# A change to a kernel

A Trainium2 kernel in raw Bass. Each change is traced through the code before it is run; then its result is given, and at the end why.

## The inputs

From the reference program:

~~~python
kernel_name = 'mk_gnn_preln_d1_gnn_r8_884bc8'
~~~

The reference program's inputs, by name, type and shape:

~~~text
x: float32 [12500, 128]
src: int32 [400000]
dst: int32 [400000]
edge_attr_32: float32 [400000, 32]
edge_weight1: float32 [400000, 1]
node_vec1: float32 [12500, 1]
L0_gnn_w_src: float32 [128, 128]
L0_gnn_b_src: float32 [128]
L0_gnn_w_dst: float32 [128, 128]
L0_gnn_fc_w1: float32 [32, 64]
L0_gnn_fc_b1: float32 [64]
L0_gnn_fc_w2: float32 [64, 64]
L0_gnn_fc_b2: float32 [64]
L0_gnn_fc_w3: float32 [64, 128]
L0_gnn_fc_b3: float32 [128]
L0_gnn_w_sep: float32 [128, 256]
L0_gnn_b_sep: float32 [256]
L0_gnn_alpha_dot: float32 [1, 8, 16]
L0_gnn_w_proj: float32 [128, 128]
L0_gnn_b_proj: float32 [128]
~~~

## The kernel

This version passes the check below. Parts that the changes do not touch are left out, as marked.

~~~python
import concourse.bass as bass
from concourse import mybir
from contextlib import ExitStack
P = 128
N, E, C = 12500, 400000, 128
RAD, FC = 32, 64
H, AH = 8, 16
NB = -(-N // P)
CE = 2 * P
REL_W = CE // 2
ROW_W = REL_W + CE
TE = 2 * CE
SUB = TE // P
NT = -(-E // CE)
G = 16
LAG = 30
NI = -(-(NT + NB - 1) // (2 * G)) * 2 * G
NTILE = NI // 2
NG = NTILE // G
TPAD = NI - NB + 1
EPAD = TPAD * CE
NK = NI // P
# ... lines 23 to 26 left out
AW = H * HV
# ... lines 28 to 34 left out
def need(eng, sem, count):
    if isinstance(count, int) and count <= 0:
        return
    eng.wait_ge(sem, count)
def drive(eng, body, total, unroll):
    last = total // unroll - 1
    for j in range(unroll):
        body(0, j)
    with eng.Fori(1, last) as g:
        for j in range(unroll):
            body(g, j)
    for i in range(last * unroll, total):
        body(i // unroll, i % unroll)
def stream(eng, step, last=NG + 2):
    for g in range(last):
        for j in range(G):
            step(g, j)
def gnn_kernel(nc, x, src, dst, edge_attr, edge_weight, w_src, b_src, w_dst, fc_w1, fc_b1, fc_w2, fc_b2,
# ... lines 53 to 57 left out
    def sb(name, shape, dt=f32):
        return ctx.enter_context(nc.sbuf_tensor(name, shape, dt))
# ... lines 60 to 69 left out
    src_s = dram("src_s", (TPAD, CE), i32)
    dst_s = dram("dst_s", (TPAD, CE))
    ea_s = dram("ea_s", (TPAD, CE))
# ... lines 73 to 78 left out
    mask_rows = dram("mask_rows", (NI, CE), bf16)
    pen_rows = dram("pen_rows", (NI + 1, CE), bf16)
# ... lines 81 to 83 left out
    with ctx:
# ... lines 85 to 93 left out
        w1 = sb("w1", [P, 2, P])
# ... lines 95 to 110 left out
        z_ps = ctx.enter_context(nc.psum_tensor("z_ps", [P, 2, 512], f32))
        xT_ps = ctx.enter_context(nc.psum_tensor("xT_ps", [P, 512], f32))
        a_ps = ctx.enter_context(nc.psum_tensor("a_ps", [P, 512], f32))
        v_ps = ctx.enter_context(nc.psum_tensor("v_ps", [P, 512], f32))
        sc_ps = ctx.enter_context(nc.psum_tensor("sc_ps", [P, 512], f32))
        rad_ps = ctx.enter_context(nc.psum_tensor("rad_ps", [P, 2, 512], f32))
        PS = [z_ps[:, 0]] + [v[:, :] for v in (xT_ps, a_ps, v_ps, sc_ps)] + [z_ps[:, 1], rad_ps[:, 0], rad_ps[:, 1]]
# ... lines 118 to 127 left out
        firsts = node_stage.enter_context(nc.sbuf_tensor("firsts", [1, NT - 1], f32))
        s_est = node_stage.enter_context(nc.semaphore("edges_stored"))
        tail = N - (NB - 1) * P
        with ExitStack() as part, nc.Block() as block:
            def tb(name, shape, dt=f32):
                return part.enter_context(nc.sbuf_tensor(name, shape, dt))
            def ts(name):
                return part.enter_context(nc.semaphore(name))
# ... lines 136 to 146 left out
            def _(sp):
                sp.dma_start(dst_in[:, :], dst.rearrange("(p j) -> p j", p=P)).then_inc(s_ein, 16)
                sp.dma_start(firsts_in[:, :], bass.AP(tensor=dst.tensor, offset=dst.offset + CE, ap=[[0, 1], [CE, NT - 1]]),
# ... lines 150 to 205 left out
        with ExitStack() as part, nc.Block() as block:
            def tb(name, shape, dt=f32):
                return part.enter_context(nc.sbuf_tensor(name, shape, dt))
            def ts(name):
                return part.enter_context(nc.semaphore(name))
# ... lines 211 to 229 left out
            for n in range(2):
                for moving in (False, True):
                    tag = f"{n}{int(moving)}"
                    n_digit = 4 if n == 0 else 2
                    loops.append((n, moving, n_digit, n_digit + (5 if moving else 1),
                                  ts("free" + tag), ts("loaded" + tag), ts("vector" + tag), ts("product" + tag),
# ... lines 236 to 368 left out
        with ExitStack() as part, nc.Block() as block:
            def tb(name, shape, dt=f32):
                return part.enter_context(nc.sbuf_tensor(name, shape, dt))
            def ts(name):
                return part.enter_context(nc.semaphore(name))
            S = 7
# ... lines 375 to 405 left out
            src_g = tb("src_g", [P, 2, CE], i32)
            ea_g = tb("ea_g", [P, 2, CE])
            drow = tb("drow", [P, 2, CE + 1])
            chg = tb("chg", [P, 2, CE])
            rel = tb("rel", [P, 2, CE])
            inside = tb("inside", [P, 2, CE])
            src_f = tb("src_f", [P, 2, CE])
            pen = tb("pen", [P, 2, CE], bf16)
            mask = tb("mask", [P, 2, CE], bf16)
            rel_b = tb("rel_b", [P, 2, CE], bf16)
            idx_t = tb("idx_t", [P, 2, CE], i32)
# ... lines 417 to 444 left out
            def _(sp):
                sp.wait_ge(s_wz, 1)
                loads = []
                for i in range(2):
                    cols = slice(FC * i, FC * (i + 1))
                    for r in range(2):
                        loads.append((w1[RAD * (2 * i + r):RAD * (2 * i + r + 1), r, cols], fc_w1))
# ... lines 452 to 500 left out
            def _(pool):
# ... lines 502 to 505 left out
                def gather_rows(k):
# ... lines 507 to 510 left out
                    need(pool, s_row, RS * (k - 1))
                    need(pool, s_out[u], 80 * (k // 2))
                    pool.sem_inc(s_go, 1)
                    at = bass.IndirectOffsetOnAxis(ap=chunk_c[:, k:k + 1], axis=0)
                    pool.indirect_dma_start(drow[:, u, 1:CE + 1], None, dst_s, at).then_inc(s_dg[u], 16)
# ... lines 516 to 522 left out
            def _(dve):
                for t in (w1, w2, adot):
# ... lines 525 to 535 left out
                for n, (a, z) in enumerate(pieces):
                    last = dve.tensor_scalar(below[:, a:z], PS[4 + n][:, 0:z - a], first_node[:, :], None, ALU.is_lt)
                last.then_inc(s_v, 1)
# ... lines 539 to 560 left out
                dve.tensor_scalar(prev_f[:, :], chunk_f[:, :], float(CE), -1.0, ALU.mult, ALU.add).then_inc(s_ci, 1)
# ... lines 562 to 596 left out
                def steering(n):
# ... lines 598 to 600 left out
                    elif n == 1:
                        dve.wait_ge(s_word, 4)
                        dve.tensor_tensor(moves[:, :, :], moves[:, :, :], weights[:, :, :], ALU.mult).then_inc(s_word, 1)
                    elif n == 2:
                        dve.wait_ge(s_word, 5)
                        dve.tensor_reduce(words[:, :], moves[:, :, :], mybir.AxisListType.X, ALU.add).then_inc(s_word, 1)
                    elif n == 3:
                        dve.wait_ge(s_word, 6)
                        dve.tensor_copy(steer[:, :], words[:, :])
                    elif n == 4:
# ... lines 611 to 613 left out
                        for q in range(4):
                            last = dve.tensor_scalar(adot[:, q, H * q:H * (q + 1)], adot_in[:, :], 0.8, None, ALU.mult)
                        last.then_inc(s_sel, 1)
                def src_rows(b):
                    dve.wait_ge(s_mm, b + 1)
                    need(dve, s_nst[b % S], 32 * (b // S))
# ... lines 620 to 623 left out
                def item_steps(k):
                    u = k % 2
                    b = RS * k
                    d = drow[:, u, 1:CE + 1]
                    need(dve, s_out[u], 80 * (k // 2))
                    need(dve, s_turn, k - 1)
# ... lines 630 to 633 left out
                    dve.tensor_tensor(chg[:, u], d, drow[:, u, 0:CE], ALU.not_equal).then_inc(s_row, 1)
# ... lines 635 to 644 left out
                    dve.tensor_reduce(item_rows[:, 1, k:k + 1], chg[:, u, 1:CE], mybir.AxisListType.X, ALU.add).then_inc(s_row, 1)
# ... lines 646 to 652 left out
                def indices(k):
                    u = k % 2
                    dve.wait_ge(s_turn, k + 1)
                    need(dve, s_out[u], 80 * (k // 2))
                    dve.tensor_copy(idx_t[:, u].rearrange("p (i r) -> p i r", r=2),
                                    turned_ps[u][:, 0:CE].rearrange("p (r i) -> p i r", r=2)).then_inc(s_idxd, 1)
                    dve.tensor_copy(rel_tab[:, CE * k:CE * (k + 1)].rearrange("p (i r) -> p i r", r=2),
                                    turned_ps[u][:, CE:2 * CE].rearrange("p (r i) -> p i r", r=2)).then_inc(s_idxd, 1)
# ... lines 661 to 676 left out
                first, inner = (lines[:, n, 0:NI].rearrange("o (t i) -> o t i", i=2) for n in range(2))
# ... lines 678 to 681 left out
                dve.tensor_tensor(rows_b, by_group(inner[:, :, 0]), by_group(first[:, :, 1]), ALU.add).then_inc(s_pens, 1)
# ... lines 683 to 685 left out
                dve.tensor_tensor(rows_f, rows_b, by_group(first[:, :, 0]), ALU.add).then_inc(s_pens, 1)
# ... lines 687 to 689 left out
            def _(act):
# ... lines 691 to 695 left out
                def norm(b):
                    need(act, s_hT, b - 1)
                    act.activation(h[:, b % 2, :], xs[:, b, :], ACT.Relu, bias=shift[:, b:b + 1], scale=rstd[:, b:b + 1]).then_inc(s_h, 1)
                def copy_hT(b):
                    act.wait_ge(s_hT, b + 1)
                    need(act, s_mm, b - 1)
                    act.activation(hT[:, b % 2, :], PS[b % 2][:, 0:C], ACT.Copy).then_inc(s_hTs, 1)
                def first_part(b):
                    act.wait_ge(s_mm, b + 1)
                    need(act, s_nst[b % S], 32 * (b // S))
# ... lines 706 to 721 left out
            def _(pe):
                pe.wait_ge(s_v, 1)
                for n, (a, z) in enumerate(pieces):
                    last = pe.matmul(PS[4 + n][:, 0:z - a], lhsT=ones[0:1, :], rhs=firsts[:, a:z], start=True, stop=True)
                last.then_inc(s_table, 1)
                pe.wait_ge(s_v, 5)
                for n in range(2):
                    for k in range(NK):
                        last = pe.matmul(PS[3][:, NK * n + k:NK * n + k + 1], lhsT=begun[0:NB, P * k + 1 - n:P * (k + 1) + 1 - n], rhs=ones_b[0:NB, 0:1],
                                         start=True, stop=True)
                last.then_inc(s_table, 1)
# ... lines 733 to 737 left out
                def transpose(b):
                    pe.wait_ge(s_h, b + 1)
                    need(pe, s_hTs, b - 1)
                    pe.transpose(PS[b % 2][:, 0:C], h[:, b % 2, :], ident[:, :]).then_inc(s_hT, 1)
                def product(b):
# ... lines 743 to 746 left out
                    need(pe, s_p1, b - 1)
                    pe.matmul(PS[4 + b % 2][:, 0:C], lhsT=hT[:, b % 2, :], rhs=wnode[:, C:2 * C], start=True, stop=True)
                    pe.matmul(PS[2 + b % 2][:, 0:C], lhsT=hT[:, b % 2, :], rhs=wnode[:, 0:C], start=True, stop=True).then_inc(s_mm, 1)
                def turn(k):
                    u = k % 2
                    need(pe, s_idxd, 2 * (k - 1))
# ... lines 753 to 755 left out
                    for r in range(2):
                        last = pe.transpose(turned_ps[u][:, CE + r * P:CE + (r + 1) * P], rel[:, u, r * P:(r + 1) * P], ident[:, :])
                    last.then_inc(s_turn, 1)
                transpose(0)
                transpose(1)
                for b in range(NB):
                    product(b)
# ... lines 763 to 779 left out
        with ExitStack() as part, nc.Block() as block:
            def tb(name, shape, dt=f32):
                return part.enter_context(nc.sbuf_tensor(name, shape, dt))
            def ts(name):
                return part.enter_context(nc.semaphore(name))
            U, R, V = 4, 4, 32
            KS = 21
            AHEAD = U - 1
            UA = 8
            AHEAD_A = UA - 1
            NPAIR = NTILE // 2
            X1, X2, XF = 2 * AW, 2 * AW + 32, 2 * AW + 64
            attr = tb("attr", [P, UA, P])
# ... lines 793 to 798 left out
            h2 = tb("h2", [P, 2 * CE])
            apart = tb("apart", [P, 4, CE])
# ... lines 801 to 826 left out
            s_attr = [ts(f"attr_in{u}") for u in range(UA // 2)]
# ... lines 828 to 832 left out
            s_z1, s_h1, s_z2, s_h2, s_rad, s_rads = ts("z1_done"), ts("h1_done"), ts("z2_done"), ts("h2_done"), ts("rad_done"), ts("rad_scaled")
            s_hotT, s_D, s_xT, s_msg = ts("hotT_done"), ts("dst_rows_done"), ts("xT_done"), ts("message_done")
            s_a, s_sil, s_al, s_v, s_vout = ts("alpha_in_done"), ts("silu_done"), ts("alpha_done"), ts("values_done"), ts("values_copied")
            s_sc, s_hot, s_wv, s_agg, s_run = ts("scores_done"), ts("hot_done"), ts("weighted"), ts("aggregated"), ts("run_done")
# ... lines 837 to 839 left out
            s_apart = ts("places_apart")
            def there(t):
                return not isinstance(t, int) or 0 <= t < NTILE
            def group(n):
                return not isinstance(n, int) or 0 <= n < NG
            def later(g, j, d):
                return g + (j + d) // G, (j + d) % G
# ... lines 847 to 852 left out
            def _(sp):
                at = {}
                to_come = {}
                def steer_to(g, j):
# ... lines 857 to 863 left out
                    for i in range(2):
# ... lines 865 to 867 left out
                        at["block"] = nc.s_assert_within(sp.snap(at["block"]), 0, NB - 1, skip_runtime_bounds_check_because="there are NB blocks")
# ... lines 869 to 872 left out
                def load_attr(g, j, attr_v):
                    t = G * g + j
                    u = t % UA
                    items = steer_to(g, j)
                    if t >= UA and t % 2 == 0:
                        need(sp, s_z1, (t - UA) // 2 + 1)
                    rows = slice(2 * RAD * (j % 2), 2 * RAD * (j % 2 + 1))
                    for i, (c, b) in enumerate(items):
                        sp.dma_start(attr[rows, 2 * (u // 2) + i], attr_v[bass.ds(c, 1)].rearrange("o f e -> (o f) e")).then_inc(s_attr[u // 2], 16)
                    to_come[t] = [b for c, b in items]
                def load(g, j):
# ... lines 884 to 886 left out
                    need(sp, s_D, t - U + 1)
# ... lines 888 to 890 left out
                    if t % 2 == 0:
                        need(sp, s_rads, k - 1)
                        sp.dma_start(rows_bc[:, k % 2].rearrange("p i w -> p (i w)"),
                                     edge_rows.rearrange("(k i) w -> k (i w)", i=4)[bass.ds(k, 1), :].broadcast_to((P, 4 * ROW_W))).then_inc(s_rows[k % 2], 16)
                def load_masks(n):
                    need(sp, s_soft, KS * n - 1)
# ... lines 897 to 905 left out
                def store(g, j):
                    k = (G * g + j) // 2
                    sp.wait_ge(s_run, 4 * k + 4)
                    sp.dma_start(sums[bass.ds(4 * k, 4)].rearrange("i p c -> p i c"),
                                 run[:, 2 * (k % 2):2 * (k % 2) + 2].rearrange("p n i c -> p (n i) c")).then_inc(s_rst[k % 2], 16)
                def stepper(attr_v):
                    def step(g, j):
                        t = G * g + j
                        if there(t + AHEAD_A):
                            load_attr(*later(g, j, AHEAD_A), attr_v)
                        if there(t + AHEAD):
                            load(*later(g, j, AHEAD))
                        if there(t) and j == 1:
                            if not (isinstance(g, int) and g == 0):
                                sp.wait_ge(s_gath[U - 1], 64 * U * g)
                                sp.dma_start(idx[:, 1], idx_rows[bass.ds(2 * g + 1, 1)].rearrange("o p c -> p (o c)")).then_inc(s_idx[1], 16)
                        if there(t) and j == 9 and group(g + 1):
                            sp.wait_ge(s_gath[U - 1], 64 * U * g + 128)
                            sp.dma_start(idx[:, 0], idx_rows[bass.ds(2 * g + 2, 1)].rearrange("o p c -> p (o c)")).then_inc(s_idx[0], 16)
                        if group(g) and j == 14:
                            load_masks(g)
                        if j % 2 == 0 and there(t - LAG - 1):
                            store(*later(g, j, -LAG - 1))
                    for half in range(2):
                        sp.dma_start(idx[:, half], idx_rows[half]).then_inc(s_idx[half], 16)
                    for j in range(AHEAD_A):
                        load_attr(0, j, attr_v)
                        if j < AHEAD:
                            load(0, j)
                    stream(sp, step)
                flag = sp.value_load(unsorted[0:1, 0:1], min_val=0, max_val=1)
                with sp.If(flag == 0):
                    stepper(attr_t)
                with sp.Else():
                    stepper(attr_t_sorted)
                for r in range(2):
                    sp.wait_ge(s_rst[r], 16 * (NPAIR // 2))
            @block.gpsimd
            def _(pool):
                def gather(g, j):
                    t = G * g + j
                    u = j % U
                    if j % 8 == 0:
                        pool.wait_ge(s_idx[j // 8], 16 * g + 16)
                    need(pool, s_xT, t - U + 1)
                    pool.sem_inc(s_go, 1)
                    for s in range(SUB):
                        at = SUB * (j % 8) + s
                        pool.indirect_dma_start(gath[:, u, s], None, msg_src,
                                                bass.IndirectOffsetOnAxis(ap=idx[:, j // 8, at:at + 1], axis=0)).then_inc(s_gath[u], 16)
                stream(pool, gather, NG)
            @block.vector
            def _(dve):
                def soft(n, j):
                    k = KS * n
                    if j == 1:
                        dve.wait_ge(s_sc, 4 * n + 4)
                        dve.wait_ge(s_pm, 160 * n + 160)
                        need(dve, s_wp, n)
                        dve.scalar_tensor_tensor(shifted[:, :], sc_ps[:, :], score_bias[:, :], mask[:, :], ALU.add, ALU.add).then_inc(s_soft, 1)
# ... lines 966 to 976 stand in the diff
                        dve.tensor_tensor(fwd[:, :], fwd[:, :], bwd[:, :], ALU.max).then_inc(s_soft, 1)
                    elif j == 6:
                        dve.wait_ge(s_x1, n + 1)
                        dve.tensor_copy(ends_h[:, :], rad_ps[0:H, 1, X1:X1 + 2 * G]).then_inc(s_soft, 1)
                        dve.wait_ge(s_soft, k + 7)
                        dve.tensor_tensor_scan(carry[:, 1:G + 1], row_pen[:, 0:G], ends_h[:, 0:G], carry[:, 0:1], ALU.add, ALU.max).then_inc(s_soft, 1)
                        dve.tensor_tensor_scan(carry[:, 18:18 + G][:, ::-1], row_pen[:, G:2 * G][:, ::-1], ends_h[:, G:2 * G][:, ::-1],
                                               -BIG, ALU.add, ALU.max).then_inc(s_soft, 1)
                        dve.wait_ge(s_soft, k + 9)
                        dve.tensor_tensor(drop[:, :], carry[:, 0:1], carry[:, 18:19], ALU.subtract).then_inc(s_soft, 1)
                    elif j == 8:
                        dve.wait_ge(s_soft, k + 10)
                        dve.tensor_scalar(drop[:, :], drop[:, :], 0.0, None, ALU.min).then_inc(s_soft, 1)
                        dve.wait_ge(s_x2, n + 1)
                        dve.tensor_tensor(carried[:, :, :], rad_ps[:, 1, X2:X2 + 2 * G].rearrange("p (w n) -> p w n", n=G),
                                          sel[:, :].unsqueeze(1).broadcast_to((P, 2, G)), ALU.mult).then_inc(s_soft, 1)
                        dve.wait_ge(s_soft, k + 12)
                        dve.tensor_reduce(carry_in[:, :], carried[:, :, :], mybir.AxisListType.X, ALU.add).then_inc(s_soft, 1)
                        dve.tensor_copy(carry[:, 0:1], carry[:, G:G + 1]).then_inc(s_soft, 1)
                    elif j == 9:
                        dve.wait_ge(s_soft, k + 14)
                        dve.tensor_tensor_scan(bwd[:, :], pen[:, 0:TE], fwd[:, :], carry_in[:, 0:1], ALU.add, ALU.max).then_inc(s_soft, 1)
                    elif j == 10:
                        dve.wait_ge(s_soft, k + 15)
                        dve.tensor_tensor_scan(fwd[:, :][:, ::-1], pen[:, 1:TE + 1][:, ::-1], bwd[:, :][:, ::-1], carry_in[:, 1:2],
                                               ALU.add, ALU.max).then_inc(s_soft, 1)
                        dve.wait_ge(s_soft, k + 16)
                        dve.tensor_tensor(shifted[:, :], shifted[:, :], fwd[:, :], ALU.subtract).then_inc(s_soft, 1)
                    elif j == 12:
                        dve.wait_ge(s_exp, n + 1)
                        dve.tensor_scalar(drop[:, :], drop[:, :], -1.0, None, ALU.add).then_inc(s_soft, 1)
                        dve.tensor_scalar(drop_hot[:, :], iota_row[0:H, :], rel_first[:, :], None, ALU.is_equal).then_inc(s_soft, 1)
                        dve.wait_ge(s_soft, k + 18)
                        dve.tensor_scalar(drop_w[:, :], ident[0:H, 0:H], drop[:, :], None, ALU.mult).then_inc(s_soft, 1)
                    elif j == 14:
                        dve.wait_ge(s_fp, n + 1)
                        dve.tensor_scalar(factor[:, :], rad_ps[:, 1, XF:XF + H], 1.0, None, ALU.add).then_inc(s_soft, 1)
                def scale_rad(g, j):
                    t = G * g + j
                    k = t // 2
                    dve.wait_ge(s_rad, k + 1)
                    dve.scalar_tensor_tensor(rads[:, j % 4:j % 4 + 2].rearrange("p n (i e) -> p (n i) e", i=2),
                                             rad_ps[:, :, :].rearrange("p n (i e) -> p (n i) e", i=2), b3[:, :],
                                             rows_bc[:, k % 2, :, REL_W:ROW_W], ALU.add, ALU.mult).then_inc(s_rads, 1)
                def mark(g, j):
                    a = G * g + j
                    u = j % 4
                    if a + LAG - 2 >= NTILE:
                        need(dve, s_agg, a - 2)
                    dve.tensor_tensor(hot[:, u:u + 2].rearrange("p n s q -> p (n s) q"), iota_row[:, :].unsqueeze(1).broadcast_to((P, 2 * SUB, P)),
                                      rel_tab[:, bass.ds(SUB * a, 2 * SUB)].unsqueeze(2).broadcast_to((P, 2 * SUB, P)), ALU.is_equal).then_inc(s_hot, 1)
                def weigh(g, j):
                    a = G * g + j
                    u = j % 4
                    if a + LAG - 1 >= NTILE:
                        need(dve, s_agg, a - 2)
                        if j == 0:
                            dve.wait_ge(s_wT, g + 1)
                    slot = G * (g % 2) + j
                    for n in range(2):
                        at = 32 * ((j + n) % 4) + H * (j // 4)
                        last = dve.tensor_tensor(wval[:, u + n], vals[:, slot + n],
                                                 wT[:, :, at:at + H].unsqueeze(3).broadcast_to((P, SUB, H, HV)), ALU.mult)
                    last.then_inc(s_wv, 1)
                def accumulate(g, j):
                    a = G * g + j
                    r = j % R
                    dve.wait_ge(s_agg, a + 1)
                    if j % 2:
                        need(dve, s_run, 2 * a)
                    before = run[:, (j - 1) % R, 1]
                    if j == 0:
                        dve.wait_ge(s_soft, KS * g + KS)
                        dve.tensor_tensor(rescaled[:, :].rearrange("p (h k) -> p h k", h=H), before.rearrange("p (h k) -> p h k", h=H),
                                          factor[:, :].unsqueeze(2).broadcast_to((P, H, HV)), ALU.mult).then_inc(s_clear, 1)
                        dve.wait_ge(s_clear, g + 2)
                        before = rescaled[:, :]
                    if j % 2 == 0:
                        need(dve, s_rst[r // 2], 16 * (4 * g + j // R))
                    dve.scalar_tensor_tensor(run[:, r, 0], before, keep[:, bass.ds(2 * a, 1)], rad_ps[:, j % 2, 0:AW],
                                             ALU.mult, ALU.add).then_inc(s_run, 1)
                    dve.wait_ge(s_run, 2 * a + 1)
                    dve.scalar_tensor_tensor(run[:, r, 1], run[:, r, 0], keep[:, bass.ds(2 * a + 1, 1)], rad_ps[:, j % 2, AW:2 * AW],
                                             ALU.mult, ALU.add).then_inc(s_run, 1)
                def step(g, j):
# ... lines 1062 to 1084 stand in the diff
                dve.wait_ge(s_clear, 1)
                scale_rad(0, 0)
                stream(dve, step)
            @block.scalar
            def _(act):
                def first(k):
                    act.wait_ge(s_z1, k + 1)
                    act.activation(h1[:, :, :, :].rearrange("p i r e -> p r i e"), z_ps[:, 0, :].rearrange("p (r i e) -> p r i e", r=2, i=2),
                                   ACT.Silu, bias=b1[:, :]).then_inc(s_h1, 1)
# ... lines 1094 to 1106 stand in the diff
                    act.wait_ge(s_v, t + 1)
                    act.activation(vals[:, G * (g % 2) + j, :, :, 0:AH], v_ps[:, :].rearrange("p (s h k) -> p s h k", s=SUB, h=H), ACT.Copy).then_inc(s_vout, 1)
                def step(g, j):
# ... lines 1110 to 1121 stand in the diff
                        act.activation(wT[:, :, :].rearrange("p s n -> p (s n)"), v_ps[:, :], ACT.Copy).then_inc(s_wT, 1)
# ... lines 1123 to 1154 stand in the diff
                    last.then_inc(s_rad, 1)
                def dst_part(g, j):
                    t = G * g + j
                    if j % 2 == 0:
                        pe.wait_ge(s_hotT, t // 2 + 1)
                    for i in range(2):
                        cols = slice(CE * i, CE * (i + 1))
                        for n in range(PARTS):
                            last = pe.matmul(xT_ps[:, cols], lhsT=win[:, j % U, i, n], rhs=hotT[:, j % 4, cols],
                                             start=(i == 0 and n == 0), stop=False, skip_group_check=True)
                    last.then_inc(s_D, 1)
# ... lines 1166 to 1171 stand in the diff
                            s = 2 * i + r
                            last = pe.matmul(rad_ps[:, j % 2, AW * i:AW * (i + 1)], lhsT=hot[:, j % 4, s], rhs=wval[:, j % 4, s].rearrange("p h k -> p (h k)"),
                                             start=(r == 0), stop=(r == 1))
                    last.then_inc(s_agg, 1)
                def scores(g, w):
                    pe.wait_ge(s_al, G * g + 4 * w + 4)
                    if w == 0:
                        need(pe, s_soft, KS * (g - 1) + 1)
                    for a in range(4):
                        last = pe.matmul(sc_ps[32 * a:32 * a + 32, :], lhsT=adot[:, w], rhs=sil[:, (4 * w + a) % 8], start=(w == 0), stop=(w == 3),
                                         tile_position=(0, 32 * a), skip_group_check=True)
                    last.then_inc(s_sc, 1)
                def soft(n, j):
                    if j == 6:
                        pe.wait_ge(s_soft, KS * n + 5)
                        pe.matmul(rad_ps[0:H, 1, X1:X1 + 2 * G], lhsT=head_of[:, :], rhs=ends[:, :], start=True, stop=True).then_inc(s_x1, 1)
                    elif j == 8:
                        pe.wait_ge(s_soft, KS * n + 9)
                        pe.matmul(rad_ps[:, 1, X2:X2 + G], lhsT=head_of_t[:, :], rhs=carry[:, 0:G], start=True, stop=True)
                        pe.matmul(rad_ps[:, 1, X2 + G:X2 + 2 * G], lhsT=head_of_t[:, :], rhs=carry[:, 19:19 + G], start=True, stop=True).then_inc(s_x2, 1)
                    elif j == 12:
                        pe.wait_ge(s_exp, n + 1)
                        need(pe, s_vout, min(G * (n + 1) + j, NTILE))
                        for s in range(SUB):
                            last = pe.transpose(v_ps[:, s * P:(s + 1) * P], shifted[:, s * P:(s + 1) * P], ident[:, :])
                        last.then_inc(s_wp, 1)
                    elif j == 14:
                        pe.wait_ge(s_soft, KS * n + 20)
                        pe.matmul(rad_ps[:, 1, XF:XF + H], lhsT=drop_hot[:, :], rhs=drop_w[:, :], start=True, stop=True).then_inc(s_fp, 1)
                def small_read(n, j):
                    if j in (7, 9, 15):
                        pe.wait_ge(s_soft, KS * n + {7: 7, 9: 12, 15: KS}[j])
                def step(g, j):
# ... lines 1205 to 1217 stand in the diff
                        aggregate(*later(g, j, -LAG))
                    if group(g - 1) and j in (6, 8, 14):
                        soft(g - 1, j)
                    if j % 4 == 0 and there(t - 1):
                        scores(g if j else g - 1, j // 4 - 1 if j else 3)
                    if group(g - 1) and j == 12:
                        soft(g - 1, j)
# ... lines 1225 to 1256 stand in the diff
            def tb(name, shape, dt=f32):
                return part.enter_context(nc.sbuf_tensor(name, shape, dt))
            def ts(name):
                return part.enter_context(nc.semaphore(name))
            S, NP, CH = 7, NB // 2, 14
            tail = N - (NB - 1) * P
            rows_x = tb("rows_x", [P, NB, C])
            agg = tb("agg", [P, S, 2, H, HV])
            den, share = tb("den", [P, S, 2, H]), tb("share", [P, S, 2])
            mean, meanT = tb("mean", [P, S, 2, C]), tb("meanT", [P, S, 2, C])
            bias_in, bias_t, bias_out, shared = tb("bias_in", [P, H, AH]), tb("bias_t", [P, P]), tb("bias_out", [P, C]), tb("shared", [P, 2, 2, C])
            s_in = [ts(f"sums_in{u}") for u in range(S)]
            s_x = [ts(f"rows_in{n}") for n in range(3)]
            s_inv, s_mean, s_xb = ts("reciprocal_steps"), ts("mean_steps"), ts("rows_biased")
            s_T, s_Ts, s_mm, s_fin = ts("meanT_done"), ts("meanT_copied"), ts("projected"), ts("out_ready")
            s_bias, s_bw, s_out = ts("biases_added"), ts("bias_projected"), ts("out_stored")
            def load_x(eng, c):
                if c < NB // CH - 1:
                    eng.dma_start(rows_x[:, CH * c:CH * (c + 1)], x[P * CH * c:P * CH * (c + 1), :].rearrange("(b p) c -> p b c", p=P)).then_inc(s_x[c % 3], 16)
                else:
                    eng.dma_start(rows_x[:, CH * c:NB - 1], x[P * CH * c:P * (NB - 1), :].rearrange("(b p) c -> p b c", p=P)).then_inc(s_x[c % 3], 16)
                    eng.dma_start(rows_x[0:tail, NB - 1], x[P * (NB - 1):N, :]).then_inc(s_x[c % 3], 16)
            def load_sums(eng, q, i):
                u = q % S
                last = eng.value_load(last_item[0:1, 2 * q + i:2 * q + i + 1], min_val=0, max_val=NI - 1)
                need(eng, s_mean, 2 * (q - S + 1))
                eng.dma_start(agg[:, u, i].rearrange("p h k -> p (h k)"), sums[bass.ds(last, 1)].rearrange("o p c -> p (o c)")).then_inc(s_in[u], 16)
            @block.sync
            def _(sp):
                def store(c):
                    sp.wait_ge(s_fin, CH // 2 * (c + 1))
                    if c < NB // CH - 1:
                        sp.dma_start(out[P * CH * c:P * CH * (c + 1), :].rearrange("(b p) c -> p b c", p=P), rows_x[:, CH * c:CH * (c + 1)]).then_inc(s_out, 16)
                    else:
                        sp.dma_start(out[P * CH * c:P * (NB - 1), :].rearrange("(b p) c -> p b c", p=P), rows_x[:, CH * c:NB - 1]).then_inc(s_out, 16)
                        sp.dma_start(out[P * (NB - 1):N, :], rows_x[0:tail, NB - 1]).then_inc(s_out, 16)
                for q in range(NP):
                    load_sums(sp, q, 0)
                    if q == 1:
                        load_x(sp, 0)
                    if q % S == S - 2 and q > S:
                        store(q // S - 1)
                store(NB // CH - 1)
                sp.wait_ge(s_out, 16 * (NB // CH + 1))
            @block.gpsimd
            def _(pool):
                pool.wait_ge(s_bw, 5)
                for q in range(NP):
                    pair = rows_x[:, 2 * q:2 * q + 2]
                    pool.wait_ge(s_mean, 2 * q + 2)
                    pool.tensor_tensor(shared[:, q % 2], bias_out[:, :].unsqueeze(1).broadcast_to((P, 2, C)),
                                       share[:, q % S].unsqueeze(2).broadcast_to((P, 2, C)), ALU.mult).then_inc(s_bias, 1)
                    pool.wait_ge(s_bias, 2 * q + 1)
                    pool.wait_ge(s_xb, q // (CH // 2) + 1)
                    pool.tensor_tensor(pair, pair, shared[:, q % 2], ALU.add).then_inc(s_bias, 1)
            @block.vector
            def _(dve):
                dve.memset(rows_x[:, NB - 1], 0.0).then_inc(s_bw, 1)
                dve.tensor_copy(bias_in[:, :, :], bval[:, :, 1, :]).then_inc(s_bw, 1)
# ... lines 1316 to 1327 left out
                def divide(q):
                    u = q % S
                    dve.wait_ge(s_inv, inverse_at(q))
                    need(dve, s_T, q - S + 1)
                    dve.tensor_tensor(mean[:, u].rearrange("p i (h k) -> p (i h) k", h=H), agg[:, u, :, :, 0:AH].rearrange("p i h k -> p (i h) k"),
                                      den[:, u].rearrange("p i h -> p (i h)").unsqueeze(2).broadcast_to((P, 2 * H, AH)), ALU.mult).then_inc(s_mean, 1)
                    need(dve, s_bias, 2 * (q - S) + 1)
# ... lines 1335 to 1359 left out
            def _(act):
# ... lines 1361 to 1364 left out
                for q in range(NP):
# ... lines 1366 to 1368 left out
                    if q % (CH // 2) == 0 and c < NB // CH:
                        need(act, s_xb, c - 2)
                        load_x(act, c)
                    act.wait_ge(s_T, q + 1)
                    need(act, s_mm, q - S + 1)
                    act.activation(meanT[:, q % S].rearrange("p i c -> p (i c)"), PS[q % 2][:, 0:2 * P], ACT.Copy).then_inc(s_Ts, 1)
            @block.tensor
            def _(pe):
# ... lines 1377 to 1380 left out
                def turn(q):
                    pe.wait_ge(s_mean, 2 * q + 1)
                    need(pe, s_Ts, q if q > 1 else 0)
                    for i in range(2):
                        last = pe.transpose(PS[q % 2][:, i * P:(i + 1) * P], mean[:, q % S, i], ident[:, :])
                    last.then_inc(s_T, 1)
                def project(q):
                    pe.wait_ge(s_Ts, q + 2)
                    need(pe, s_fin, q - 1)
                    for i in range(2):
                        last = pe.matmul(PS[2 + q % 2][:, i * C:(i + 1) * C], lhsT=meanT[:, q % S, i], rhs=wproj[:, :], start=True, stop=True)
                    last.then_inc(s_mm, 1)
# ... lines 1393 to 1422 left out
~~~

## The check

Each version is built for the chip and then run in the instruction-level simulator with its race detector on. The run must end, and the outputs must be finite and agree with the reference within bounds. A version can fail by a data race, a semaphore race, a deadlock, NaN or inf, wrong values, a read of memory that it has not written, or a refusal by the build. The simulator fills memory that was never written with NaN and refuses most reads of bytes that still belong to an earlier tile.

## Change 1, to the kernel above

~~~diff
--- before.py
+++ after.py
@@ -966,11 +966,11 @@
                     elif j == 2:
                         dve.wait_ge(s_soft, k + 1)
                         dve.tensor_tensor_scan(fwd[:, :], pen[:, 0:TE], shifted[:, :], -BIG, ALU.add, ALU.max).then_inc(s_soft, 1)
-                    elif j == 3:
+                    elif j == 4:
                         dve.tensor_tensor_scan(bwd[:, :][:, ::-1], pen[:, 1:TE + 1][:, ::-1], shifted[:, :][:, ::-1], -BIG, ALU.add, ALU.max).then_inc(s_soft, 1)
                         dve.wait_ge(s_soft, k + 2)
                         dve.tensor_scalar(ends[:, 0:G], sel[:, :], fwd[:, TE - 1:TE], None, ALU.mult).then_inc(s_soft, 1)
-                    elif j == 4:
+                    elif j == 5:
                         dve.wait_ge(s_soft, k + 4)
                         dve.tensor_scalar(ends[:, G:2 * G], sel[:, :], bwd[:, 0:1], None, ALU.mult).then_inc(s_soft, 1)
                         dve.wait_ge(s_soft, k + 5)
@@ -1062,23 +1062,30 @@
                     t = G * g + j
                     if there(t):
                         dve.wait_ge(s_xT, t + 1)
+                        if j % 2 == 0:
+                            dve.wait_ge(s_rads, t // 2 + 1)
                         dve.tensor_tensor(msgT[:, j % 2], xT_ps[:, :], rads[:, j % 4], ALU.mult).then_inc(s_msg, 1)
                     if group(g - 1) and j == 14:
                         soft(g - 1, j)
-                    if there(t - LAG):
-                        accumulate(*later(g, j, -LAG))
                     if j % 2 == 0:
                         if there(t + 2 - LAG):
                             mark(*later(g, j, 2 - LAG))
-                    elif there(t + 1 - LAG):
-                        weigh(*later(g, j, 1 - LAG))
-                    if group(g - 1) and j != 14:
-                        soft(g - 1, j)
+                        if there(t - LAG):
+                            accumulate(*later(g, j, -LAG))
+                        if group(g - 1) and j != 14:
+                            soft(g - 1, j)
+                    else:
+                        if there(t - LAG):
+                            accumulate(*later(g, j, -LAG))
+                        if there(t + 1 - LAG):
+                            weigh(*later(g, j, 1 - LAG))
+                        if there(t + 1):
+                            scale_rad(*later(g, j, 1))
                     if there(t):
                         dve.wait_ge(s_sil, t + 1)
                         dve.scalar_tensor_tensor(sil[:, j % 8], a_ps[:, :], 0.25, sil[:, j % 8], ALU.mult, ALU.add).then_inc(s_al, 1)
-                        if j % 2 and there(t + 1):
-                            scale_rad(*later(g, j, 1))
+                    if j % 2 and group(g - 1):
+                        soft(g - 1, j)
                 dve.memset(vals[:, :, :, :, AH], 1.0)
                 dve.memset(run[:, R - 1, 1], 0.0)
                 dve.memset(carry[:, :], -BIG).then_inc(s_clear, 1)
@@ -1094,13 +1101,12 @@
                 def second(k):
                     act.wait_ge(s_z2, k + 1)
                     act.activation(h2[:, :], z_ps[:, 1, :], ACT.Silu, bias=b2[:, :]).then_inc(s_h2, 1)
-                def prepare_hotT(g, j):
-                    t = G * g + j
-                    k = t // 2
+                def measure(g, j):
+                    k = (G * g + j) // 2
                     act.wait_ge(s_rows[k % 2], 80 * (k // 2) + 80)
                     act.activation(apart[:, :, :], rows_bc[:, k % 2, :, 0:REL_W].bitcast(bf16), ACT.Square, bias=row_below[:, :]).then_inc(s_apart, 1)
-                    act.wait_ge(s_apart, k + 2)
-                    need(act, s_D, t - 2)
+                def prepare_hotT(g, j):
+                    act.wait_ge(s_apart, (G * g + j) // 2 + 2)
                     act.activation(hotT[:, j % 4:j % 4 + 2].rearrange("p n (i e) -> p (n i) e", i=2), apart[:, :, :], ACT.Relu, bias=1.0, scale=-1.0).then_inc(s_hotT, 1)
                 def copy_values(g, j):
                     t = G * g + j
@@ -1110,12 +1116,9 @@
                     t = G * g + j
                     if there(t - 1):
                         copy_values(*later(g, j, -1))
-                    if there(t) and j % 2 == 0:
-                        k = t // 2
-                        if k + 1 < NPAIR:
-                            second(k + 1)
-                        if k + 2 < NPAIR:
-                            first(k + 2)
+                    if j % 2 and there(t + 1):
+                        second((t + 1) // 2)
+                        prepare_hotT(*later(g, j, 1))
                     if group(g - 1) and j == 12:
                         n = g - 1
                         act.wait_ge(s_wp, n + 1)
@@ -1123,32 +1126,38 @@
                     if there(t):
                         act.wait_ge(s_a, t + 1)
                         act.activation(sil[:, j % 8], a_ps[:, :], ACT.Silu, bias=ba[:, :]).then_inc(s_sil, 1)
+                    if j % 2 and there(t + 3):
+                        first((t + 3) // 2)
                     if group(g - 1) and j == 11:
                         n = g - 1
                         act.wait_ge(s_soft, KS * n + 17)
                         act.activation(shifted[:, :], shifted[:, :], ACT.Exp)
                         act.activation(drop[:, :], drop[:, :], ACT.Exp).then_inc(s_exp, 1)
-                    if there(t) and j % 2 == 0 and there(t + 2):
-                        prepare_hotT(*later(g, j, 2))
+                    if j % 2 == 0 and there(t + 2):
+                        measure(*later(g, j, 2))
                 act.activation(row_below[:, :], row_number[:, :], ACT.Copy, scale=-1.0).then_inc(s_apart, 1)
                 act.wait_ge(s_apart, 1)
+                measure(0, 0)
+                prepare_hotT(0, 0)
                 first(0)
                 second(0)
                 first(1)
-                prepare_hotT(0, 0)
                 stream(act, step)
             @block.tensor
             def _(pe):
-                def z1(k):
+                def z1(k, r):
                     u = k % (UA // 2)
-                    pe.wait_ge(s_attr[u], 64 * (k // (UA // 2)) + 64)
-                    for r in range(2):
-                        last = pe.matmul(z_ps[:, 0, CE * r:CE * (r + 1)], lhsT=w1[:, r], rhs=attr[:, 2 * u:2 * u + 2].rearrange("p i e -> p (i e)"),
-                                         start=True, stop=True)
-                    last.then_inc(s_z1, 1)
+                    if r == 0:
+                        pe.wait_ge(s_attr[u], 64 * (k // (UA // 2)) + 64)
+                        need(pe, s_h1, k)
+                    product = pe.matmul(z_ps[:, 0, CE * r:CE * (r + 1)], lhsT=w1[:, r], rhs=attr[:, 2 * u:2 * u + 2].rearrange("p i e -> p (i e)"),
+                                        start=True, stop=True)
+                    if r:
+                        product.then_inc(s_z1, 1)
                 def z2(k):
                     pe.matmul(z_ps[:, 1, :], lhsT=w2[:, :], rhs=h1[:, :, :, :].rearrange("p i r e -> p (i r e)"), start=True, stop=True).then_inc(s_z2, 1)
                 def radial(k):
+                    pe.wait_ge(s_h2, k + 1)
                     for n in range(2):
                         rows = slice(FC * n, FC * (n + 1))
                         last = pe.matmul(rad_ps[:, n, :], lhsT=w3[rows, :], rhs=h2[rows, :], start=True, stop=True, tile_position=(FC * n, 0))
@@ -1166,6 +1175,7 @@
                 def aggregate(g, j):
                     a = G * g + j
                     if j % 2 == 0:
+                        need(pe, s_rads, min(a + LAG, NTILE - 1) // 2 + 1 if isinstance(a, int) else (a + LAG) // 2 + 1)
                         pe.wait_ge(s_wv, a // 2 + 1)
                     for i in range(2):
                         for r in range(2):
@@ -1205,13 +1215,13 @@
                     t = G * g + j
                     q = j % 2
                     if there(t):
-                        if j % 2 == 0:
-                            pe.wait_ge(s_rads, t // 2 + 1)
                         pe.wait_ge(s_gath[j % U], 64 * (4 * g + j // U) + 64)
                         for s in range(SUB):
                             last = pe.matmul(xT_ps[:, s * P:(s + 1) * P], lhsT=gath[:, j % U, s], rhs=ident[:, :], is_transpose=True,
                                              start=False, stop=True, skip_group_check=True)
                         last.then_inc(s_xT, 1)
+                        if there(t // 2 * 2 + 4):
+                            z1(t // 2 + 2, q)
                     if group(g - 1):
                         small_read(g - 1, j)
                     if there(t - LAG):
@@ -1225,32 +1235,25 @@
                     if there(t):
                         pe.wait_ge(s_msg, t + 1)
                         pe.matmul(a_ps[:, :], lhsT=wa[:, :], rhs=msgT[:, q], start=True, stop=True).then_inc(s_a, 1)
+                        if q and there(t + 1):
+                            need(pe, s_run, 2 * (t - LAG) + 2)
+                            radial((t + 1) // 2)
                         need(pe, s_vout, t)
                         if group(g - 1) and j == 12:
                             pe.wait_ge(s_wT, g)
                         for s in range(SUB):
                             last = pe.matmul(v_ps[:, s * P:(s + 1) * P], lhsT=msgT[:, q, s * P:(s + 1) * P], rhs=wv[:, :], start=True, stop=True)
                         last.then_inc(s_v, 1)
-                        if q:
-                            k = t // 2
-                            need(pe, s_run, 2 * (t - LAG) + 2)
-                            if k + 1 < NPAIR:
-                                radial(k + 1)
-                            if k + 2 < NPAIR:
-                                z2(k + 2)
-                            if k + 3 < NPAIR:
-                                z1(k + 3)
+                        if q == 0 and there(t + 2):
+                            z2(t // 2 + 1)
                         if there(t + 1):
                             dst_part(*later(g, j, 1))
-                z1(0)
-                pe.wait_ge(s_h1, 1)
+                for r in range(2):
+                    z1(0, r)
+                z1(1, 0)
                 z2(0)
-                z1(1)
-                pe.wait_ge(s_h2, 1)
+                z1(1, 1)
                 radial(0)
-                pe.wait_ge(s_h1, 2)
-                z2(1)
-                z1(2)
                 dst_part(0, 0)
                 stream(pe, step)
         with ExitStack() as part, nc.Block() as block:
~~~

### Trace

**Step 1. The hunks.**
- DVE `soft`: the stage at `j == 3` moves to 4 and the one at 4 moves to 5 (`fwd`, `bwd`, `ends`, `s_soft`).
- DVE `step`: `msgT` gains `dve.wait_ge(s_rads, t // 2 + 1)` on even j. `mark`, `accumulate`, `weigh`, `scale_rad` and `soft` are reordered. `scale_rad` now precedes the `sil` update on odd j, and odd `soft` comes last.
- ACT: `prepare_hotT` splits into `measure` (`apart`, `s_apart`) and `prepare_hotT` (`hotT`). `need(act, s_D, t - 2)` goes. `second`, `first` and `prepare_hotT` move to odd steps.
- PE: `z1` is split by r and gains `need(pe, s_h1, k)`. `radial` gains the `s_h2` wait.
- PE `aggregate`: gains a `s_rads` need on even j.
- PE `step`: loses `pe.wait_ge(s_rads, t // 2 + 1)`. `z1`, `radial` and `z2` move. The prologue is rewritten.

**Step 2. Constants.** NT = 1563 and NB = 98, so NI = 1664, NTILE = 832, NG = 52, NPAIR = 416. `stream` is a Python loop, so every t is an integer. LAG = 30.

**Step 3. Soft counts.** j=1 gives k+1 and j=2 gives k+2. The new j=4 gives k+3 and k+4. The new j=5 gives k+5, then k+6 for the max. j=6 gives k+7 to k+10. The order of increments is unchanged, so each wait keeps its meaning. PE `soft(n, 6)` waits for k+5, which DVE issues one step earlier, so there is no cycle.

**Step 4. z1, first and bank z_ps[:,0].** Can `z1(k, 0)` overwrite what `first(k-1)` reads? `need(pe, s_h1, k)` closes it. The second half's `start=True` clears only has_written bits and not data (the Trainium skill, PSUM page), and nothing accumulates there. Prologue: z1(0), then z1(1,0) waits for s_h1 1, then z2(0), z1(1,1), radial(0). ACT runs first(0), second(0), first(1), and each finds its producer. At t=0, z1(2,0) needs s_h1 2, supplied by first(1). At t=2, z1(3,0) needs 3, from first(2) in ACT step 1, whose s_z1 3 comes from z1(2,1) in PE step 1. No cycle.

**Step 5. z2 without a wait.** z2(k) reads h1 at even t = 2k-2. In the middle, z1(k+1,0) in the same step waited for s_h1 k+1. At the end, t = 828, `there(832)` is false, so that wait is missing for z2(415). However, `need(pe, s_vout, 828)` stands before z2. The copy of tile 827 is issued in ACT step 828, after first(415) in step 827, and the skill gives ScalarE a strict FIFO queue. That covers it.

h1 reuse: first(m+2) follows second(m+1), which waited for z2(m+1). h2 reuse: z2(m+2) is issued after radial(m+1), and matmuls complete in program order, so the `s_z2` wait in `second` covers it. z_ps[:,1]: radial(m+1) waited for s_h2 m+2 before z2(m+2).

**Step 6. hotT without s_D.** prepare_hotT(2k) runs in ACT step 2k-1 and overwrites the slots of tiles 2k-4 and 2k-3. `copy_values(2k-2)` earlier in that step waits for s_v 2k-1, and that product follows dst_part(2k-3) on PE. Ordered. `apart`: s_apart is 1 from `row_below`, then k+2 after measure(k). The prepare wait is t//2+2, so 3 for tile 2, supplied by the measure in ACT step 0. `rows_bc` reload: load(t) waits for s_D t-3, which implies hotT of pair k-2 and therefore its measure.

**Step 7. DVE.** rads: scale_rad(k) in step 2k-1, then step 2k waits for s_rads k+1. `mark` at step t overwrites slots of tiles t-32 and t-31. DVE's s_xT t+1 wait follows aggregate(t-31) on PE. `weigh` reuses older slots than that. `accumulate` for odd a precedes `scale_rad`, so radial's s_run need has no cycle.

**Step 8. rad_ps after the removed s_rads wait.** Writers on PE are `radial` (both banks), `aggregate`, and the small matmuls of `soft` into bank 1. The reader that the removed wait guarded is `scale_rad`, over `rad_ps[:, :, :]`. The old step waited on every even t for scale_rad(t/2) before anything else. The new wait sits only in `aggregate`, under `if there(t - LAG)`. For t >= 30 even, aggregate runs before `soft`, and s_rads t//2+1 covers both. In the tail, `min(a + LAG, NTILE - 1)` caps it. What of t < 30? Group 1 starts at t=16, so `group(g - 1)` is already true for t=22 and t=24 with no aggregate.

**Step 9. t=22, j=6.** soft(0,6) writes X1 after waiting for `KS * n + 5` = 5. Count 5 is issued at the end of DVE step 21, after scale_rad(11) in that step. VectorE is FIFO, so this write is ordered behind the read.

**Step 10. t=24, j=8.** PE step 23 issues radial(12) into both banks, then v(23) and dst_part(24). DVE step 23 issues msgT(23), then scale_rad(12), waiting for s_rad 13. PE step 24 then runs:
- `s_gath[0]`: the pool waits only on s_xT and indices.
- z1(14,0) with s_h1 14: first(13) in ACT step 23 depends on silu(23), z1(13) and second(12). These trace back to msgT(23), which precedes scale_rad(12) on DVE.
- `small_read(0, 8)`: j is not in (7, 9, 15).
- aggregate: t-30 = -6, skipped.
- soft(0,8): `pe.wait_ge(s_soft, KS * n + 9)`, value 9. DVE raises it in step 22, `soft(0, 6)`, before scale_rad(12) exists in its queue.

The matmuls then write `rad_ps[:, 1, X2:X2 + G]` and the next G columns, all partitions, inside the 512 columns scale_rad(12) reads. Could step 23 supply the order? Its s_msg 24 precedes scale_rad(12), s_vout 23 is ACT work, and radial's s_run count is negative, so skipped. The scores wait on s_al comes after soft(0,8). No chain leads from the end of scale_rad(12) to this write.

**Step 11. Later places.** For g >= 2, aggregate's need precedes soft at j=8. At t=30, j=14, aggregate(0) runs. At t=28, j=12, the transposes go to v_ps. The gap is the single first-group occurrence, yet it is in every run.

**Step 12. Weighing.** Buffer reuse and the wait counts traced elsewhere hold, and no deadlock appears. The unordered pair is soft(0,8) on PE writing bank 1 against scale_rad(12) on DVE reading it, both a same-address overlap and a same-bank access. The skill says such a PSUM access from two engines must be guarded by semaphore. The forecast is that the race detector reports this at t=24. A pass would require the detector to look only at actual overlap in time and the first(13) wait to delay PE enough.

Verdict before the run: it fails with a data race (chance of passing: 10 in 100).

### Result

The version failed with a data race.

~~~text
PsumBankConflict: PSUM bank conflict (core 0): PE WRITE(rad_ps) and the earlier DVE READ(rad_ps) both use PSUM bank 7, partitions 0-31, and nothing orders them: the earlier instruction is DVE instruction #660 and engine PE is only synchronized with DVE instructions through #659.
Prior Instruction I-91251 : DVE TensorScalarPtr wait:S[rad_done]>=13 out=[dt.float32@rads_set:[[2048, 128], [1, 1024]]] in=[dt.float32@rad_ps_set:[[1024, 128], [1, 1024]], dt.float32@b3_set:[[1, 128], [1, 1]], dt.float32@rows_bc_set+128:[[3072, 128], [384, 4], [1, 256]]] op0=AluOpType.add reverse0=False op1=AluOpType.mult reverse1=False apply_transpose=False is_tensor_scalar_addr=False is_scalar_tensor_tensor=True is_tensor_tensor_scan=False negate_second_output=False  update:S[rad_scaled]++1
Current Instruction I-110814 :  PE Matmult wait:S[softmax_steps]>=9 out=[dt.float32@rad_ps_set+816:[[1024, 128], [1, 16]]] in=[dt.float32@carry_set:[[36, 8], [1, 16]], dt.float32@head_of_t_set:[[128, 8], [1, 128]]] start_tensor_calc=True stop_tensor_calc=True tile_size=(32, 128) tile_position=(0, 0) 
~~~

## Trying a fix

Step 10 found this fault. PE I-110814 is the X2 matmul of `soft(0, 8)`, with its wait for 9; DVE #660 is `scale_rad(12)`, waiting for `rad_done` 13. The repair tried supplies an `s_rads` wait of 13 before that matmul, capped at 416 for the last group.

~~~diff
--- before.py
+++ after.py
@@ -1198,4 +1198,5 @@
                     elif j == 8:
                         pe.wait_ge(s_soft, KS * n + 9)
+                        pe.wait_ge(s_rads, min(G * (n + 1) + j, NTILE - 1) // 2 + 1)
                         pe.matmul(rad_ps[:, 1, X2:X2 + G], lhsT=head_of_t[:, :], rhs=carry[:, 0:G], start=True, stop=True)
                         pe.matmul(rad_ps[:, 1, X2 + G:X2 + 2 * G], lhsT=head_of_t[:, :], rhs=carry[:, 19:19 + G], start=True, stop=True).then_inc(s_x2, 1)
~~~

For n = 0 the wait is 24 // 2 + 1 = 13, raised by `scale_rad(12)` in DVE step 23, whose producer `radial(12)` stands in PE step 23, so no cycle forms. For n = 51 the cap gives 416, the last count reached. Later groups already hold this order through `aggregate`. The remaining risk is a second fault hidden behind the first, likely in the removed `s_D` wait or the moved `z2`; both trace as ordered. Chance of passing: 86 in 100.

The patched version passed the check.

The pass confirms, in the simulator, that the added `s_rads` wait orders the X2 write of the first group; it was not run on a chip. The patch cures the fault and keeps every line of the change. What it gives up is the freedom of `soft(0, 8)` to run ahead of `scale_rad(12)`. In the other groups the new wait repeats a count that `aggregate` has already waited for. No hunk was tested alone, and no printed place shows the same slip.

## Why change 1 failed

The rule is on the Trainium skill's PSUM page: accesses by two engines to one bank and quadrant need a semaphore between them.

In the kernel before the change, `pe.wait_ge(s_rads, t // 2 + 1)` stood at the head of each even step under `there(t)`, ahead of every PE write to `rad_ps` in that step, whether or not `aggregate` ran.

By that page a run on a chip may be spoiled: a collision raises an error, and the colliding reads mostly return wrong data. A write that lands first would also replace columns that `scale_rad` has yet to read. Not run on a chip.

The trace in hindsight. The forecast before the first run was right. Step 10 decided it, naming the reader, the writer, the step and both counts. The message also agrees with step 9, since the run reports no conflict for `soft(0, 6)` at t=22. The patched version's pass supports, in the simulator, the closings in steps 4 to 7, whose lines it leaves as they were, and step 11's finding that the gap is a single occurrence, since there the patch adds no new count. Step 12's condition for a pass, a detector that looks only at overlap in time, is not how this one works: it reports that "nothing orders them". The second fault that the try's forecast allowed for did not appear. The verdict did not rest on left-out lines.

To carry over. When a wait that stood at the head of a step moves into a helper that runs only under a further condition, list every later writer of the guarded PSUM bank and test the first trips where the helper is skipped but another writer already runs, here t=22 and t=24 with LAG = 30.
